# A change to a kernel

A Trainium2 kernel in Tile. Each change is traced through the code before it is run; then its result is given, and at the end why.

## The reference

~~~python
import numpy as np
import jax
import jax.numpy as jnp
def _softmax(x, axis=-1):
    return jax.nn.softmax(x, axis=axis)
def _gelu(x):
    return jax.nn.gelu(x, approximate=True)
def _silu(x):
    return jax.nn.silu(x)
def _sigmoid(x):
    return jax.nn.sigmoid(x)
def _layernorm(x, axis=-1, eps=1e-5):
    m = jnp.mean(x, axis=axis, keepdims=True)
    v = jnp.var(x, axis=axis, keepdims=True)
    return (x - m) / jnp.sqrt(v + eps)
def _scatter_add(tgt, idx, src, axis=0):
    return tgt.at[idx].add(src)
def _segment_sum(src, seg, n):
    return jax.ops.segment_sum(src, seg, n)
kernel_name = 'mk_adj_ffn_d1_adj_256_b60fc5'
def setup_inputs(seed: int = 0):
    np.random.seed(seed)
    _w = jnp.asarray
    def _rec_inputs():
        import jax
        import jax.numpy as jnp
        _gk = jax.random.key(seed)
        x = -0.0005207 + 1.001 * jax.random.normal(jax.random.fold_in(_gk, 1), (4096, 256), jnp.float32)
        _w = (1.0 + jnp.arange(4096, dtype=jnp.float32)) ** -0.5
        _w = _w / _w.mean()
        _pij = jnp.clip(0.00195312 * _w[:, None] * _w[None, :], 0.0, 1.0)
        _a = jax.random.uniform(jax.random.fold_in(_gk, 2), (4096, 4096)) < _pij
        _a = jnp.logical_or(_a, jnp.eye(4096, dtype=bool))
        _af = _a.astype(jnp.float32)
        _af = _af * jax.random.uniform(jax.random.fold_in(_gk, 3), (4096, 4096), jnp.float32, 0.05, 1)
        adj = _af
        return x, adj
    x, adj = _rec_inputs()
    def _L0_gnn_setup():
        import jax, jax.numpy as jnp
        import numpy as np
        N, F, OUT = (8192, 256, 256)
        key = jax.random.key(seed)
        k1, k2, k3, k4 = jax.random.split(key, 4)
        features = jax.random.normal(k1, (N, F), dtype=jnp.float32)
        adj = jax.random.uniform(k2, (N, N), dtype=jnp.float32)
        gain = float(np.sqrt(2.0))
        b_n = gain * np.sqrt(6.0 / (F + F))
        neigh_W = jax.random.uniform(k3, (F, F), dtype=jnp.float32, minval=-b_n, maxval=b_n)
        b_l = gain * np.sqrt(6.0 / (2 * F + OUT))
        lin_W = jax.random.uniform(k4, (OUT, 2 * F), dtype=jnp.float32, minval=-b_l, maxval=b_l)
        return {'features': features, 'adj': adj, 'neigh_W': neigh_W, 'lin_W': lin_W}
    _L0_gnn_all = _L0_gnn_setup()
    _L0_gnn_in = {k: v for k, v in _L0_gnn_all.items() if k in ('neigh_W', 'lin_W', )}
    del _L0_gnn_all
    def _L0_ffn_setup():
        import jax, jax.numpy as jnp
        import numpy as np
        B, T, C = (64, 384, 256)
        NH, NKV = (4, 2)
        HD = C // NH
        NREP = NH // NKV
        NE, TOPK = (8, 2)
        HID = int(8 / 3 * C)
        EPS_RMS = 1e-06
        def _rope_tables(t_len):
            inv_freq = 1.0 / 10000.0 ** (np.arange(0, HD, 2, dtype=np.float32) / HD)
            t = np.arange(t_len, dtype=np.float32)
            freqs = np.outer(t, inv_freq)
            emb = np.concatenate([freqs, freqs], axis=-1)
            return (jnp.asarray(np.cos(emb)), jnp.asarray(np.sin(emb)))
        def _rotate_half(x):
            h = x.shape[-1] // 2
            return jnp.concatenate([-x[..., h:], x[..., :h]], axis=-1)
        def _rmsnorm(v, w):
            return v * jax.lax.rsqrt(jnp.mean(v * v, axis=-1, keepdims=True) + EPS_RMS) * w
        key = jax.random.key(seed)
        ks = jax.random.split(key, 10)
        s = lambda k, shape: jax.random.normal(k, shape, jnp.float32) * 0.02
        return {'x': jax.random.normal(ks[0], (B, T, C), jnp.float32), 'ln1_w': jnp.ones((C,), jnp.float32), 'ln2_w': jnp.ones((C,), jnp.float32), 'wq': s(ks[1], (NH * HD, C)), 'wk': s(ks[2], (NKV * HD, C)), 'wv': s(ks[3], (NKV * HD, C)), 'wo': s(ks[4], (C, C)), 'router_w': s(ks[5], (NE, C)), 'w1': s(ks[6], (NE, HID, C)), 'w2': s(ks[7], (NE, C, HID)), 'w3': s(ks[8], (NE, HID, C))}
    _L0_ffn_all = _L0_ffn_setup()
    _L0_ffn_in = {k: v for k, v in _L0_ffn_all.items() if k in ('ln1_w', 'ln2_w', 'wq', 'wk', 'wv', 'wo', 'router_w', 'w1', 'w2', 'w3', )}
    del _L0_ffn_all
    return {
        "x": x,
        "adj": adj,
        "L0_gnn_neigh_W": _L0_gnn_in["neigh_W"],
        "L0_gnn_lin_W": _L0_gnn_in["lin_W"],
        "L0_ffn_ln1_w": _L0_ffn_in["ln1_w"],
        "L0_ffn_ln2_w": _L0_ffn_in["ln2_w"],
        "L0_ffn_wq": _L0_ffn_in["wq"],
        "L0_ffn_wk": _L0_ffn_in["wk"],
        "L0_ffn_wv": _L0_ffn_in["wv"],
        "L0_ffn_wo": _L0_ffn_in["wo"],
        "L0_ffn_router_w": _L0_ffn_in["router_w"],
        "L0_ffn_w1": _L0_ffn_in["w1"],
        "L0_ffn_w2": _L0_ffn_in["w2"],
        "L0_ffn_w3": _L0_ffn_in["w3"],
    }
def reference(x, adj, L0_gnn_neigh_W, L0_gnn_lin_W, L0_ffn_ln1_w, L0_ffn_ln2_w, L0_ffn_wq, L0_ffn_wk, L0_ffn_wv, L0_ffn_wo, L0_ffn_router_w, L0_ffn_w1, L0_ffn_w2, L0_ffn_w3):
    import jax
    import jax.numpy as jnp
    def _L0_gnn_ref(features, adj, neigh_W, lin_W):
        import jax, jax.numpy as jnp
        import numpy as np
        N, F, OUT = (8192, 256, 256)
        h = features @ neigh_W.T
        deg = adj.sum(axis=1, keepdims=True) + 1.0
        h = adj @ h / deg
        z = jnp.concatenate([features, h], axis=-1) @ lin_W.T
        return z
    def _L0_ffn_ref(x, ln1_w, ln2_w, wq, wk, wv, wo, router_w, w1, w2, w3):
        import jax, jax.numpy as jnp
        import numpy as np
        B, T, C = (64, 384, 256)
        NH, NKV = (4, 2)
        HD = C // NH
        NREP = NH // NKV
        NE, TOPK = (8, 2)
        HID = int(8 / 3 * C)
        EPS_RMS = 1e-06
        def _rope_tables(t_len):
            inv_freq = 1.0 / 10000.0 ** (np.arange(0, HD, 2, dtype=np.float32) / HD)
            t = np.arange(t_len, dtype=np.float32)
            freqs = np.outer(t, inv_freq)
            emb = np.concatenate([freqs, freqs], axis=-1)
            return (jnp.asarray(np.cos(emb)), jnp.asarray(np.sin(emb)))
        def _rotate_half(x):
            h = x.shape[-1] // 2
            return jnp.concatenate([-x[..., h:], x[..., :h]], axis=-1)
        def _rmsnorm(v, w):
            return v * jax.lax.rsqrt(jnp.mean(v * v, axis=-1, keepdims=True) + EPS_RMS) * w
        Bx, Tx, Cx = x.shape
        h = _rmsnorm(x, ln1_w)
        q = (h @ wq.T).reshape(Bx, Tx, NH, HD).transpose(0, 2, 1, 3)
        k = (h @ wk.T).reshape(Bx, Tx, NKV, HD).transpose(0, 2, 1, 3)
        v = (h @ wv.T).reshape(Bx, Tx, NKV, HD).transpose(0, 2, 1, 3)
        cos, sin = _rope_tables(Tx)
        cos, sin = (cos[None, None], sin[None, None])
        q = q * cos + _rotate_half(q) * sin
        k = k * cos + _rotate_half(k) * sin
        k = jnp.repeat(k, NREP, axis=1)
        v = jnp.repeat(v, NREP, axis=1)
        scores = jnp.einsum('bhtd,bhsd->bhts', q, k) / jnp.sqrt(jnp.float32(HD))
        causal = jnp.tril(jnp.ones((Tx, Tx), dtype=bool))
        scores = jnp.where(causal[None, None], scores, jnp.float32(-1e+30))
        att = jax.nn.softmax(scores, axis=-1)
        y = jnp.einsum('bhts,bhsd->bhtd', att, v).transpose(0, 2, 1, 3).reshape(Bx, Tx, Cx)
        x = x + y @ wo.T
        flat = _rmsnorm(x, ln2_w).reshape(-1, Cx)
        probs = jax.nn.softmax(flat @ router_w.T, axis=-1)
        tp, ti = jax.lax.top_k(probs, TOPK)
        tp = tp / (jnp.sum(tp, axis=-1, keepdims=True) + 1e-09)
        weights = jnp.sum(tp[..., None] * jax.nn.one_hot(ti, NE, dtype=flat.dtype), axis=1)
        out = jnp.zeros_like(flat)
        for e in range(NE):
            hh = jax.nn.silu(flat @ w1[e].T) * (flat @ w3[e].T)
            out = out + weights[:, e:e + 1] * (hh @ w2[e].T)
        return x + out.reshape(Bx, Tx, Cx)
    x = x + _L0_gnn_ref(_layernorm(x, axis=-1), adj, L0_gnn_neigh_W, L0_gnn_lin_W)
    x = x + _L0_ffn_ref((_layernorm(x, axis=-1))[None], L0_ffn_ln1_w, L0_ffn_ln2_w, L0_ffn_wq, L0_ffn_wk, L0_ffn_wv, L0_ffn_wo, L0_ffn_router_w, L0_ffn_w1, L0_ffn_w2, L0_ffn_w3)[0]
    return x
~~~

## The kernel

This version passes the check below. Parts that the changes do not touch are left out, as marked.

~~~python
from contextlib import ExitStack
from itertools import cycle
import concourse.bass as bass
import concourse.tile as tile
from concourse import mybir
from concourse.masks import make_identity, make_causal_mask
from concourse._compat import with_exitstack
F32 = mybir.dt.float32
I32 = mybir.dt.int32
SP = mybir.EngineType.SP
AF = mybir.ActivationFunctionType
ALU = mybir.AluOpType
AX = mybir.AxisListType
PSUM = bass.MemoryType.PSUM
P = 128
N = 4096
C = 256
NB = 8
TB = 4
NH, NKV, HD = 4, 2, 64
# ... lines 21 to 23 left out
NF = 5
TAIL = HID - NF * P
# ... lines 26 to 31 left out
GR = 256
SM = 128
NA = -((NE * (GR - 1) - 2 * (N - 512)) // GR)
NW = -((NE * (GR - 1) - 2 * N) // GR)
# ... lines 36 to 41 left out
    g for _, g in sorted(
        ((g - first + 0.5) / (end - first), g)
        for first, end in ((ALONE, NW - LAST), (NW, NM)) for g in range(first, end)
    )
] + list(range(NW - LAST, NW)) + list(range(NM, NG))
PADS = 512 + SM
REG = N + SM
ROW = C + 1 + NE
# ... lines 50 to 70 left out
):
    nc = tc.nc
    ctx.enter_context(tc.manual_schedule())
    const = ctx.enter_context(tc.tile_pool(name="const", bufs=1))
    ident = const.tile([P, P], F32, name="ident")
    make_identity(nc, ident)
# ... lines 77 to 82 left out
    ones = const.tile([P, P], F32, name="ones")
    nc.gpsimd.memset(ones, 1.0)
# ... lines 85 to 107 left out
    res = [
# ... lines 109 to 112 left out
    qT = [
# ... lines 114 to 116 left out
    mv = [const.tile([P, TB, 2], F32, name=f"mv{b}") for b in range(NB)]
    rstd = [const.tile([P, TB, 1], F32, name=f"rstd{b}") for b in range(NB)]
    both = [const.tile([P, TB, 1], F32, name=f"both{b}") for b in range(NB)]
# ... lines 120 to 122 left out
    def stats(pool, b, tiles=range(TB)):
        st = pool.tile([P, TB, nc.vector.BN_STATS_DIM], F32, tag="st", name=f"st_{b}_{tiles[0]}")
        for t in tiles:
            nc.vector.bn_stats(st[:, t, :], res[b][:, t, :])
        for t in tiles:
            nc.vector.bn_aggr(mv[b][:, t, :], st[:, t, :])
    def power(dst, src, scale, eps):
        nc.gpsimd.tensor_scalar(dst, src, scale, eps, op0=ALU.mult, op1=ALU.add)
        nc.gpsimd.tensor_tensor(dst, dst, half[:, 0 : dst.shape[1]], op=ALU.pow)
    BOTH = (1.0 + EPS_RMS, EPS_LN * EPS_RMS)
    def normed(dst, b, t, scale):
        nc.vector.tensor_scalar(
            dst, res[b][:, t, :], mv[b][:, t, 0:1], scale, op0=ALU.subtract, op1=ALU.mult
        )
    kv_scope = ExitStack()
    kvp = kv_scope.enter_context(tc.tile_pool(name="kv", bufs=1))
    kT = [kvp.tile([P, 512], F32, name=f"kT{b}") for b in range(NB)]
    vv = [kvp.tile([P, TB, NKV * HD], F32, name=f"vv{b}") for b in range(NB)]
    def ratio(pool, b):
        r = pool.tile([P, TB, 1], F32, tag="ratio", name=f"ratio_{b}")
        nc.vector.reciprocal(r, both[b])
        nc.vector.tensor_mul(r, r, rstd[b])
        return r
    def rotated(pool, b, t, hT, pj, ro, r2, cs, sn, unscale):
        for c in range(2):
            nc.tensor.matmul(
                pj[:, 0 : QK + NE], hT[:, c, t * P : (t + 1) * P], wqkv_sb[:, c, 0 : QK + NE],
                start=(c == 0), stop=(c == 1),
            )
        nc.scalar.activation(
            first_lg[b][:, t, :], pj[:, QK : QK + NE], AF.Copy, scale=unscale[:, t]
        )
        qk = pj[:, 0:QK].rearrange("p (h s d) -> p h s d", s=2, d=HD // 2)
# ... lines 156 to 169 left out
        nc.vector.tensor_reduce(nm, sq, AX.X, ALU.add)
        nc.vector.tensor_max(norms, norms, nm.rearrange("p h o -> p (h o)"))
    def heads(b, t, hT, ro, tr):
        rof = ro.rearrange("p h s d -> p (h s d)")
        trf = tr.rearrange("p a b i -> p (a b) i")
        for c in range(2):
            nc.tensor.matmul(
                trf[:, 3, :], hT[:, c, t * P : (t + 1) * P], wqkv_sb[:, c, QK + NE :],
                start=(c == 0), stop=(c == 1),
            )
        for m in range(3):
            nc.tensor.transpose(trf[:, m, :], rof[:, m * P : (m + 1) * P], ident)
        nc.scalar.copy(qT[b][:, :, t * P : (t + 1) * P], trf[:, 0:2, :])
        nc.scalar.copy(kT[b][:, t * P : (t + 1) * P], trf[:, 2, :])
        nc.scalar.copy(vv[b][:, t, :], trf[:, 3, :])
    with (
        tc.tile_pool(name="gw", bufs=1) as gw,
        tc.tile_pool(name="adjs", bufs=3) as adjs,
        tc.tile_pool(name="gs", bufs=1) as gs,
        tc.tile_pool(name="gx", bufs=2) as gx,
        tc.tile_pool(name="g_tr", bufs=2, space=PSUM) as p_tr,
        tc.tile_pool(name="g_pj", bufs=2, space=PSUM) as p_pj,
        tc.tile_pool(name="g_acc0", bufs=2, space=PSUM) as p_acc0,
        tc.tile_pool(name="g_acc1", bufs=2, space=PSUM) as p_acc1,
    ):
        blocks = {}
        def load_x(b):
            nc.sync.dma_start(res[b], x_blocks[b])
        def load(n):
            if n < NB * NB:
                blocks[n] = adjs.tile([P, TB, 512], F32, tag="a", name=f"a_{n // NB}_{n % NB}")
                nc.sync.dma_start(blocks[n], adj[n // NB, n % NB])
        for h in range(2):
            some = slice(h * TB // 2, (h + 1) * TB // 2)
            nc.sync.dma_start(res[0][:, some], x_blocks[0][:, some])
# ... lines 205 to 214 stand in the diff
            load(n)
            load_x(4 + n)
        tables = {}
        def load_tables(b):
            for k, table, last_sb in (("cos", cos, cos_l), ("sin", sin, sin_l)):
                t = last_sb
                if b < NB - 1:
                    t = gx.tile([P, TB, HD // 2], F32, tag=k, name=f"{k}_{b}", bufs=1)
                nc.sync.dma_start(
                    t, table.rearrange("(b t p) d -> b p t d", t=TB, p=P)[b]
# ... lines 225 to 238 left out
        def scale_rest():
            for c in range(2):
                for at, end, ln in (
                    (0, QK, ln1_sb), (QK, QK + NE, ln2_sb), (QK + NE, 512 + NE, ln1_sb)
                ):
                    w = wqkv_sb[:, c, at:end]
                    nc.scalar.activation(w, w, AF.Copy, scale=ln[:, c : c + 1])
        def turn_wo():
            transposed_wo = qT[5][:, :, 0:C]
            tr = p_tr.tile([P, 2, 2, P], F32, tag="tr", name="tr_wo")
            for j in range(2):
                for c in range(2):
                    nc.tensor.transpose(
                        tr[:, c, j, :], wo_sb[:, j, c * P : (c + 1) * P], ident
                    )
            nc.scalar.copy(transposed_wo, tr.rearrange("p c j i -> p c (j i)"))
        def router_wo():
            transposed_wo = qT[5][:, :, 0:C]
            ps = p_pj.tile([P, 512], F32, tag="pj", name="p_wo")
# ... lines 258 to 261 left out
                        wqkv_sb[:, c, QK : QK + NE], start=(c == 0), stop=(c == 1),
                    )
            nc.scalar.copy(
                router_sb[:, :, 0:NE], ps[:, 0 : 2 * NE].rearrange("p (j e) -> p j e", j=2)
            )
        def fold():
            for c in range(2):
                pm = p_pj.tile([P, 512], F32, tag="pj", name=f"pm_{c}")
                for k in range(2):
                    nc.tensor.matmul(
# ... lines 272 to 327 stand in the diff
            a = blocks.pop(n)
            m = {
                f"A{r + 1}{k + 1}": a[:, 2 * k : 2 * k + 2, r * 2 * P : (r + 1) * 2 * P]
                for r in range(2) for k in range(2)
            }
            m["S1"], m["S2"], m["S4"] = sums_at[n % 2]
            m["S3"] = m["A21"]
            nc.vector.tensor_add(m["S1"], m["A21"], m["A22"])
            nc.vector.tensor_sub(m["S2"], m["S1"], m["A11"])
# ... lines 337 to 418 stand in the diff
                stats(gx, b)
                var = mv[b][:, :, 1:2]
# ... lines 421 to 433 stand in the diff
                    gx.tile([P, 6, 2, HD // 2], F32, tag=tag, name=f"{tag}_{b}_{t}", bufs=n)
                    for tag, n in (("ro", 2), ("r2", 1))
                )
                rotated(
                    gx, b, t, made["hT"], pj, ro, r2,
                    tables[b, "cos"][:, t, None, :], tables[b, "sin"][:, t, None, :],
                    made["ratio"],
                )
                made[t] = ro
# ... lines 443 to 454 stand in the diff
        idle = p_pj.tile([P, TB, P], F32, tag="pj", name="idle")
        for n in range(26):
            nc.tensor.transpose(idle[:, n % TB], ident, ident)
        fold()
        load(2)
        for b in range(6, NB):
# ... lines 461 to 466 stand in the diff
        steps = {jb: [] for jb in range(NB)}
        for jb in range(NB):
            for f, b in ((features, jb + 1), (turned_x, jb + 2), (halve, jb + 1), (scales_x, jb + 3)):
                if b < NB or f is halve:
                    steps[jb].append(lambda f=f, b=b: f(b))
        steps[3].append(load_rest)
# ... lines 473 to 480 stand in the diff
        tc.tile_pool(name="eg", bufs=1) as eg,
        tc.tile_pool(name="ex", bufs=2) as ex,
        tc.tile_pool(name="ax", bufs=2) as ax,
        tc.tile_pool(name="a_sc0", bufs=1, space=PSUM) as p_sc0,
        tc.tile_pool(name="a_sc1", bufs=1, space=PSUM) as p_sc1,
        tc.tile_pool(name="a_sc2", bufs=1, space=PSUM) as p_sc2,
# ... lines 487 to 493 stand in the diff
            sb, i = divmod(s, TB)
            off = i * P if sb == b else 0
            w = 512 - off
            ps = next(p_sc).tile([P, 2, 512], F32, tag="sc", name=f"sc_{b}_{p}_{s}")
            for j in range(2):
                hd = slice(j * HD, (j + 1) * HD)
                nc.tensor.matmul(
                    ps[:, j, :w], kT[sb][hd, i * P : (i + 1) * P], qT[b][hd, p, off:],
                    start=True, stop=True,
# ... lines 503 to 511 left out
        def totals(b, p, s):
            off = max(s - TB * b, 0) * P
            pt = probs[b, p, s]
            if s == 0:
                sums[b, p] = ax.tile([P, 2, 512], F32, tag="sum", name=f"sum_{b}_{p}")
                if b == 0:
                    nc.vector.tensor_copy(sums[b, p], pt)
                return
            before = probs[b, p, 0] if s == 1 and b else sums[b, p]
            nc.vector.tensor_add(
                sums[b, p][:, :, off:], before[:, :, off:], pt[:, :, : 512 - off]
            )
        def values(b, p, s):
            sb, i = divmod(s, TB)
            off = i * P if sb == b else 0
            pt = probs.pop((b, p, s))
            if s == 0:
                accs[b, p] = p_y.tile([P, 512], F32, tag="y", name=f"ya_{b}_{p}")
            for j in range(2):
                hd = slice(j * HD, (j + 1) * HD)
                nc.tensor.matmul(
                    accs[b, p][hd, off:], vv[sb][:, i, hd], pt[:, j, : 512 - off],
                    start=(s == 0), stop=(s == TB * b + TB - 1),
                )
        def unload(b, p):
            ys[b, p] = ax.tile([P, 512], F32, tag=f"yT{p}", name=f"yT_{b}_{p}")
            nc.scalar.copy(ys[b, p], accs.pop((b, p)))
        def normalize(b, p):
            den = p_ms.tile([P, 512], F32, tag="ms", name=f"dn_{b}_{p}")
            total = sums.pop((b, p))
            for j in range(2):
                nc.tensor.matmul(
                    den[j * HD : (j + 1) * HD, :], ones[:, 0:HD], total[:, j, :],
# ... lines 545 to 547 left out
            nc.scalar.copy(rden, den)
            nc.vector.reciprocal(rden, rden)
            nc.vector.tensor_mul(ys[b, p], ys[b, p], rden)
        def inputs(b):
            row = ax.tile([P, TB, ROW], F32, tag="row", name=f"row_{b}")
            for t in range(TB):
                normed(row[:, t, 0:C], b, t, rstd[b][:, t])
# ... lines 555 to 565 left out
        def residual(b):
            nc.gpsimd.tensor_add(res[b], res[b], flats[b][:, :, 0:C])
            put = nc.sync.dma_start(acc_blocks[b], res[b])
            if b == ORDER[-1]:
                free(put, "first sums", "the tokens of the first groups are others")
                join(put, "last x")
        def squared(b, h):
            if h == 0:
                squares[b] = ax.tile([P, TB, 1], F32, tag="ss", name=f"ss_{b}")
            for t in range(2 * h, 2 * h + 2):
                nc.scalar.activation(
                    qT[b][:, 0, 0:C], flats[b][:, t, 0:C], AF.Square, accum_out=squares[b][:, t]
# ... lines 578 to 584 left out
        def logits(b):
            ps = p_ms.tile([P, P], F32, tag="ms", name=f"lgT_{b}")
            for c in range(2):
                for t in range(TB):
                    nc.tensor.matmul(
                        ps[32 * t : 32 * (t + 1), :], router_sb[:, c, :],
                        ys[b, c][:, t * P : (t + 1) * P],
                        start=(c == 0), stop=(c == 1), skip_group_check=True,
                        tile_position=(0, 32 * t),
                    )
            lgT = ax.tile([P, P], F32, tag="lgT", name=f"lgs_{b}", bufs=1)
            nc.scalar.copy(lgT, ps)
            picks[b] = lgT
        def weigh(b):
            ri, lgT = squares.pop(b), picks[b]
            lg = p_ms.tile([P, TB, 32], F32, tag="ms", name=f"lg_{b}")
            nc.tensor.transpose(lg.rearrange("p t e -> p (t e)"), lgT, ident)
# ... lines 602 to 608 left out
        def choose(b):
# ... lines 610 to 612 left out
            nc.vector.tensor_reduce(tot, pr, AX.X, ALU.add)
            nc.vector.reciprocal(tot, tot)
            nc.vector.tensor_mul(pr, pr, over(tot))
            def best(tag, but=None):
# ... lines 617 to 620 left out
                nc.vector.scalar_tensor_tensor(
                    cand, cand, float(2 * NE), experts, op0=ALU.mult, op1=ALU.add
# ... lines 623 to 641 left out
        def place(b):
# ... lines 643 to 660 left out
            for i, oh in ((0, oh1), (1, oh2)):
                at = small("r_cand", b)
# ... lines 663 to 719 left out
        def last_qkv():
            b, made = NB - 1, {}
            def scales():
# ... lines 723 to 726 left out
            def norm():
                made["h0"] = ax.tile([P, TB, ROW], F32, tag="row", name="h0_l")
# ... lines 729 to 732 left out
            def turned(h):
                tr = p_ms.tile([P, 2, 2, P], F32, tag="ms", name=f"tr_l{h}")
# ... lines 735 to 743 left out
            def rotate(t):
                pj = p_ms.tile([P, 512], F32, tag="ms", name=f"pq_l{t}")
                room = hTs[t % 2]
                ro, r2 = (
                    room.rearrange("p k i -> p (k i)")[:, k : k + 384].rearrange(
                        "p (h s d) -> p h s d", s=2, d=HD // 2
                    )
                    for k in (0, 384)
                )
                rotated(
                    ax, b, t, made["hT"], pj, ro, r2,
                    cos_l[:, t, None, :], sin_l[:, t, None, :], made["ratio"],
                )
                made[t] = ro
            def turn_heads(t):
                tr = p_ms.tile([P, 2, 2, P], F32, tag="ms", name=f"trq_l{t}")
                heads(b, t, made["hT"], made.pop(t), tr)
# ... lines 761 to 818 left out
        def make_table(b, whole, g0, n):
# ... lines 820 to 822 left out
            left = eg.tile([P, NE], F32, tag="left", name="left" + k)
# ... lines 824 to 826 left out
            more = eg.tile([P, NE, most], F32, tag="more", name="more" + k)
# ... lines 828 to 834 left out
            ends = eg.tile([P, NE], F32, tag="ends", name="ends" + k)
# ... lines 836 to 890 left out
        def write_pads():
            for e in range(NE):
                at = entry(pads_at[0:1, e : e + 1], e * REG + N - 512)
# ... lines 894 to 910 left out
        rows, hidden_of, inputs_of, expert_of = {}, {}, {}, {}
# ... lines 912 to 925 left out
        def load_rows(k):
            i = TURNS[k]
            n = halves(i)
            at = entry(table[0:1, 0, i : i + 1], NE * REG - (GR if i < NW else 0))
            r = ex.tile([P, HALF, ROW], F32, tag="rows", name=f"rows_{i}", bufs=5)
            get = nc.sync.dma_start(
# ... lines 932 to 937 left out
        def prepare(k, pool=p_y, tag="y"):
            i = TURNS[k]
            n = halves(i)
            tr = pool.tile([P, 2, n, P], F32, tag=tag, name=f"tx_{i}")
# ... lines 942 to 974 left out
            nc.vector.tensor_sub(m["T1"], m["G12"], m["G11"])
            nc.vector.tensor_sub(m["T3"], m["G22"], m["G12"])
            nc.vector.tensor_sub(m["T2"], m["G22"], m["T1"])
            nc.vector.tensor_sub(m["T4"], m["T2"], m["G21"])
            parts_of[k] = m
        def seven_products(k):
            i = TURNS[k]
            m = parts_of.pop(k)
            HC = C // 2
# ... lines 984 to 1000 left out
            u2 = u4 = c[0][:, 1]
            u3 = c[1][:, 1]
# ... lines 1003 to 1011 left out
        def hidden(k, step=None, behind=None):
# ... lines 1013 to 1015 left out
            hT = hTs[k % 2][:, :, 0:n]
            free_bank = k >= SEVEN[0]
            for q in range(0, NF + 1, 2):
# ... lines 1019 to 1026 left out
                both = 2 if q + 1 < NF else 1
# ... lines 1028 to 1045 left out
        def combine(k):
# ... lines 1047 to 1049 left out
            hT = hidden_of.pop(i)
# ... lines 1051 to 1076 left out
            for h in range(n):
# ... lines 1078 to 1087 left out
                at = bass.IndirectOffsetOnAxis(ap=r[:, h, C : C + 1].bitcast(I32), axis=0)
# ... lines 1089 to 1115 left out
        def at(n, steps):
            for fs in steps:
                if fs[0] is None:
                    fs = fs[1:]
# ... lines 1120 to 1129 left out
        ends = {}
# ... lines 1131 to 1134 left out
        end = 0
        for b in ORDER[:-1]:
# ... lines 1137 to 1139 left out
            end = at(start, after(b))
# ... lines 1141 to 1163 left out
        def step():
            for f in next(rest, []):
                f()
# ... lines 1167 to 1200 left out
):
    nc = tc.nc
    const = ctx.enter_context(tc.tile_pool(name="y_const", bufs=1))
    sb = ctx.enter_context(tc.tile_pool(name="y_sb", bufs=2))
    p_h = ctx.enter_context(tc.tile_pool(name="y_h", bufs=4, space=PSUM))
    p_y = ctx.enter_context(tc.tile_pool(name="y_y", bufs=2, space=PSUM))
    ident = const.tile([P, P], F32, name="y_ident")
# ... lines 1208 to 1223 left out
    for i in range(RARE):
        at = entry(table[0:1, 0, i : i + 1], NE * REG)
# ... lines 1226 to 1232 left out
        tr = p_y.tile([P, 2, P], F32, tag="y", name=f"y_tr_{i}")
# ... lines 1234 to 1239 left out
        hT = sb.tile([P, NF + 1, P], F32, tag="hT", name=f"y_hT_{i}")
# ... lines 1241 to 1260 left out
        for q in range(NF + 1):
            rows = slice(0, P) if q < NF else slice(T0, T0 + TAIL)
# ... lines 1263 to 1272 left out
        number = sb.tile([P, 1], F32, tag="number", name=f"y_number_{i}")
# ... lines 1274 to 1307 left out
):
    nc = tc.nc
    const = ctx.enter_context(tc.tile_pool(name="z_const", bufs=1))
    ident = const.tile([P, P], F32, name="z_ident")
# ... lines 1312 to 1325 left out
    res = [const.tile([P, TB, C], F32, name=f"z_res{b}") for b in range(NB)]
    qT = [const.tile([P, 2, 512], F32, name=f"z_qT{b}") for b in range(NB)]
    mv = [const.tile([P, TB, 2], F32, name=f"z_mv{b}") for b in range(NB)]
# ... lines 1329 to 1355 left out
    kvp = kv_scope.enter_context(tc.tile_pool(name="z_kv", bufs=1))
    kT = [kvp.tile([P, 512], F32, name=f"z_kT{b}") for b in range(NB)]
    vv = [kvp.tile([P, TB, NKV * HD], F32, name=f"z_vv{b}") for b in range(NB)]
    with (
        tc.tile_pool(name="z_gw", bufs=1) as gw,
        tc.tile_pool(name="z_adjs", bufs=4) as adjs,
        tc.tile_pool(name="z_gx", bufs=2) as gx,
        tc.tile_pool(name="z_g_acc", bufs=4, space=PSUM) as p_acc,
        tc.tile_pool(name="z_g_tr", bufs=2, space=PSUM) as p_tr,
        tc.tile_pool(name="z_g_pj", bufs=2, space=PSUM) as p_pj,
# ... lines 1366 to 1372 left out
        ml_sb = gw.tile([P, 2, 2 * C], F32, name="z_ml_sb")
# ... lines 1374 to 1389 left out
            pm = p_pj.tile([P, 512], F32, tag="pj", name=f"z_pm_{c}")
# ... lines 1391 to 1397 left out
        def transposed(src, dst, scale):
            for h in range(2):
                tr = p_tr.tile([P, 2, 2, P], F32, tag="tr", name="z_tr")
                for t in range(2):
                    for c in range(2):
                        nc.tensor.transpose(
                            tr[:, c, t, :], src[:, 2 * h + t, c * P : (c + 1) * P], ident
                        )
                cols = slice(h * 2 * P, (h + 1) * 2 * P)
                if scale is None:
                    nc.scalar.copy(dst[:, :, cols], tr.rearrange("p c t i -> p c (t i)"))
                else:
                    for c in range(2):
                        nc.scalar.activation(
                            dst[:, c, cols], tr[:, c].rearrange("p t i -> p (t i)"),
                            AF.Copy, scale=scale[:, c : c + 1],
                        )
# ... lines 1415 to 1419 left out
            fT = gx.tile([P, 2, 512], F32, tag="fT", name=f"z_fT_{b}")
# ... lines 1421 to 1423 left out
                pj = p_pj.tile([P, 512], F32, tag="pj", name=f"z_pf_{b}_{t}")
# ... lines 1425 to 1431 left out
        def aggregate(b):
            acc = [p_acc.tile([P, C + 1], F32, tag="acc", name=f"z_acc_{b}_{t}") for t in range(TB)]
            for jb in range(NB):
                a = adjs.tile([P, TB, 512], F32, tag="a", name=f"z_a_{b}_{jb}")
                nc.sync.dma_start(a, adj[b, jb])
                for jt in range(TB):
                    for t in range(TB):
                        nc.tensor.matmul(
                            acc[t], a[:, jt, t * P : (t + 1) * P], g[jb][:, jt, :],
                            start=(jb == 0 and jt == 0),
                            stop=(jb == NB - 1 and jt == TB - 1),
                        )
            for t in range(TB):
                deg = gx.tile([P, 2], F32, tag="deg", name=f"z_deg_{b}_{t}", bufs=4)
                nc.vector.tensor_scalar_add(deg[:, 0:1], acc[t][:, C : C + 1], 1.0)
                nc.vector.reciprocal(deg[:, 1:2], deg[:, 0:1])
                nc.vector.scalar_tensor_tensor(
                    res[b][:, t, :], acc[t][:, 0:C], deg[:, 1:2], res[b][:, t, :],
                    op0=ALU.mult, op1=ALU.add,
                )
        def qkv(b):
            layernorm_stats(gx, b)
            h0 = gx.tile([P, TB, C], F32, tag="f", name=f"z_h0_{b}")
            for t in range(TB):
                layernorm(h0[:, t, :], b, t)
            ri = rms_scale(gx, h0, b)
            for t in range(TB):
                nc.gpsimd.tensor_scalar(
                    h0[:, t, :], h0[:, t, :], ri[:, t : t + 1], None, op0=ALU.mult
                )
            hT = gx.tile([P, 2, 512], F32, tag="fT", name=f"z_hT_{b}")
            transposed(h0, hT, ln1_sb)
            for t in range(TB):
                pj = p_pj.tile([P, 512], F32, tag="pj", name=f"z_pq_{b}_{t}")
                for c in range(2):
                    nc.tensor.matmul(
                        pj, hT[:, c, t * P : (t + 1) * P], wqkv_sb[:, c, :],
                        start=(c == 0), stop=(c == 1),
                    )
                nc.scalar.copy(vv[b][:, t, :], pj[:, 384:512])
                qk = pj[:, 0:384].rearrange("p (h s d) -> p h s d", s=2, d=HD // 2)
                cs = cos_sb[:, b * TB + t, None, :]
                sn = sin_sb[:, b * TB + t, None, :]
                ro = gx.tile([P, 6, 2, HD // 2], F32, tag="ro", name=f"z_ro_{b}_{t}")
                r2 = gx.tile([P, 6, 2, HD // 2], F32, tag="r2", name=f"z_r2_{b}_{t}")
                nc.vector.tensor_mul(
                    ro.rearrange("p h s d -> p (h s) d"),
                    qk.rearrange("p h s d -> p (h s) d"),
                    cs.to_broadcast([P, 12, HD // 2]),
                )
                for s in range(2):
                    nc.vector.tensor_mul(
                        r2[:, :, s, :], qk[:, :, 1 - s, :], sn.to_broadcast([P, 6, HD // 2])
                    )
                nc.gpsimd.tensor_sub(ro[:, :, 0, :], ro[:, :, 0, :], r2[:, :, 0, :])
                nc.gpsimd.tensor_add(ro[:, :, 1, :], ro[:, :, 1, :], r2[:, :, 1, :])
                tr = p_tr.tile([P, 2, 2, P], F32, tag="tr", name=f"z_trq_{b}_{t}")
                rof = ro.rearrange("p h s d -> p (h s d)")
                trf = tr.rearrange("p a b i -> p (a b) i")
                for m in range(3):
                    nc.tensor.transpose(trf[:, m, :], rof[:, m * P : (m + 1) * P], ident)
                nc.scalar.copy(qT[b][:, :, t * P : (t + 1) * P], trf[:, 0:2, :])
                nc.vector.tensor_copy(kT[b][:, t * P : (t + 1) * P], trf[:, 2, :])
# ... lines 1495 to 1501 left out
    with (
        tc.tile_pool(name="z_sp", bufs=4) as sp,
# ... lines 1504 to 1565 left out
                tr = p_tr.tile([P, TB, P], F32, tag="tr", name=f"z_trp_{t}_{p}_{j}_{sb}")
# ... lines 1567 to 1605 left out
                tr = p_tr.tile([P, 2, 2, P], F32, tag="tr", name=f"z_try_{b}_{h}")
# ... lines 1607 to 1634 left out
                tr = p_tr.tile([P, 2, 2, P], F32, tag="tr", name=f"z_trf_{b}_{h}")
# ... lines 1636 to 1720 left out
            hT = ex.tile([P, NF + 1, 512], F32, tag="hT", name=f"z_hT_{e}_{b}")
# ... lines 1722 to 1763 left out
        before = None
# ... lines 1765 to 1849 left out
~~~

## The check

Each version is built for the chip and then run in the instruction-level simulator with its race detector on. The run must end, and the outputs must be finite and agree with the reference within bounds. A version can fail by a data race, a semaphore race, a deadlock, NaN or inf, wrong values, a read of memory that it has not written, or a refusal by the build. The simulator fills memory that was never written with NaN and refuses most reads of bytes that still belong to an earlier tile. Tile gives a tile its slot at its first write; tiles of one tag take their slots in the order in which the code first writes them, while other ready work may be reordered; a deadlock over slots is found when the kernel is built.

## Change 1, to the kernel above

~~~diff
--- before.py
+++ after.py
@@ -205,10 +205,9 @@
         wn_sb, l2_sb = qT[4][:, :, 0:C], qT[5][:, :, 0:C]
         nc.sync.dma_start(wn_sb, neigh_w.rearrange("(c p) o -> p c o", p=P))
         nc.scalar.dma_start(l2_sb, lin_t[C : 2 * C, :].rearrange("(c p) o -> p c o", p=P))
-        ml_sb = qT[6]
-        nc.scalar.dma_start(
-            ml_sb[:, :, C : 2 * C], lin_t[0:C, :].rearrange("(c p) o -> p c o", p=P)
-        )
+        m_sb = gw.tile([P, 2, C], F32, name="m_sb")
+        l1_sb = qT[6][:, :, 0:C]
+        nc.scalar.dma_start(l1_sb, lin_t[0:C, :].rearrange("(c p) o -> p c o", p=P))
         for b in range(1, 4):
             load_x(b)
         for n in range(2):
@@ -272,56 +271,59 @@
                         pm[:, :C], wn_sb[:, k, c * P : (c + 1) * P], l2_sb[:, k, :],
                         start=(k == 0), stop=(k == 1),
                     )
-                nc.scalar.copy(ml_sb[:, c, 0:C], pm[:, :C])
+                nc.scalar.copy(m_sb[:, c, :], pm[:, :C])
         G11, G12, G21, G22, T1, T2, T4 = range(7)
         T3 = G12
         HC = C // 2
-        g = [gw.tile([P, 7, 2, HC + 1], F32, name=f"g{b}") for b in range(NB)]
+        g = [gw.tile([P, 7, 2, HC], F32, name=f"g{b}") for b in range(NB)]
         PRODUCTS = (
             (1, "A11", G11), (2, "A12", G21), (3, "S4", G22), (5, "S1", T1),
             (7, "S3", T3), (6, "S2", T2), (4, "A22", T4),
         )
-        AT = {
-            1: (0, 0, HC), 2: (0, HC, HC), 6: (0, 2 * HC, HC), 7: (0, 3 * HC, HC),
-            3: (1, 0, HC + 1), 5: (1, HC + 1, HC + 1), 4: (1, 2 * HC + 2, HC),
-        }
+        BY_BANK = [next(p for p in PRODUCTS if p[0] == number) for number in (1, 2, 6, 7, 5, 3, 4)]
+        AT = {number: divmod(n, 2) for n, (number, _, _) in enumerate(BY_BANK)}
         def transposed(src, dst):
             for h in range(2):
                 tr = p_tr.tile([P, 2, 2, P], F32, tag="tr", name="tr")
                 for t in range(2):
                     for c in range(2):
-                        nc.tensor.transpose(
-                            tr[:, c, t, :], src[:, 2 * h + t, c * P : (c + 1) * P], ident
-                        )
+                        nc.tensor.transpose(tr[:, c, t, :], src(2 * h + t, c), ident)
                 cols = slice(h * 2 * P, (h + 1) * 2 * P)
                 nc.scalar.copy(dst[:, :, cols], tr.rearrange("p c t i -> p c (t i)"))
-        inputs, turned = {}, {}
+        turned = {}
         def scales_x(b, at_a_time=TB):
             for t in range(0, TB, at_a_time):
                 some = slice(t, t + at_a_time)
                 stats(gx, b, range(TB)[some])
                 power(rstd[b][:, some], mv[b][:, some, 1:2], 1.0, EPS_LN)
-            nc.gpsimd.memset(g[b][:, G22 : T1 + 1, :, HC : HC + 1], 1.0)
         def normed_x(b, t):
-            if t == 0:
-                inputs[b] = gx.tile([P, TB, C], F32, tag="f", name=f"f_{b}", bufs=1)
-            normed(inputs[b][:, t, :], b, t, rstd[b][:, t])
+            i = t // 2 * 2
+            nc.vector.tensor_scalar(
+                g[b][:, i : i + 2, t % 2, :], res[b][:, t, :].rearrange("p (h c) -> p h c", h=2),
+                mv[b][:, t, 0:1], rstd[b][:, t], op0=ALU.subtract, op1=ALU.mult,
+            )
         def turned_x(b):
             turned[b] = qT[b % 4]
-            transposed(inputs.pop(b), turned[b])
+            transposed(lambda t, c: g[b][:, t // 2 * 2 + c, t % 2, :], turned[b])
+            part = [g[b][:, k] for k in range(7)]
+            nc.vector.tensor_sub(part[T1], part[G12], part[G11])
+            nc.vector.tensor_sub(part[T3], part[G22], part[G12])
+            nc.vector.tensor_sub(part[T2], part[G22], part[T1])
+            nc.vector.tensor_sub(part[T4], part[T2], part[G21])
         halves_of = {}
-        more = gs.tile([P, 3, 2, 2 * P], F32, name="more_sums")
+        more = gs.tile([P, 4, 2, 2 * P], F32, name="more_sums")
         sums_at = [
-            tuple(
-                t.rearrange("p (k i) -> p k i", k=2)
-                for t in (qT[NB - 1][:, 0], qT[NB - 1][:, 1], kT[NB - 1])
+            (
+                *(qT[NB - 1][:, c].rearrange("p (k i) -> p k i", k=2) for c in range(2)),
+                more[:, 3],
             ),
             (more[:, 0], more[:, 1], more[:, 2]),
         ]
-        rows_at = [
-            vv[NB - 1].rearrange("p (r h) c -> p r h c", r=2),
-            gs.tile([P, 2, 2, HC], F32, name="rows_sums"),
+        neighbours = [
+            kT[NB - 1].rearrange("p (r i) -> p r i", r=2),
+            vv[NB - 1].rearrange("p (r t) c -> p r (t c)", r=2),
         ]
+        all_s = gs.tile([P, 2, 2, 2 * P], F32, name="all_s")
         def halve(n):
             if n == NB * NB:
                 return
@@ -337,82 +339,107 @@
             nc.vector.tensor_sub(m["S4"], m["A12"], m["S2"])
             nc.vector.tensor_sub(m["S3"], m["A11"], m["A21"])
             halves_of[n] = m
+            jb = n % NB
+            for i, k in ((0, 2), (1, 0)):
+                if jb == 1:
+                    nc.gpsimd.tensor_add(all_s[:, i], sums_at[(n - 1) % 2][k], sums_at[n % 2][k])
+                elif jb > 1:
+                    nc.gpsimd.tensor_add(all_s[:, i], all_s[:, i], sums_at[n % 2][k])
+            if jb == NB - 1:
+                ends = all_s[:, :, 0, :]
+                nc.gpsimd.tensor_add(ends, ends, all_s[:, :, 1, :])
+                nc.gpsimd.tensor_add(ends[:, 0], ends[:, 0], ends[:, 1])
         def features(b):
             fT = turned.pop(b)
-            for t in range(TB):
-                pj = p_pj.tile([P, 512], F32, tag="pj", name=f"pf_{b}_{t}")
-                for c in range(2):
-                    nc.tensor.matmul(
-                        pj, fT[:, c, t * P : (t + 1) * P], ml_sb[:, c, :],
-                        start=(c == 0), stop=(c == 1),
-                    )
-                if b + 1 < NB:
-                    normed_x(b + 1, t)
-                i = t // 2 * 2
-                nc.scalar.copy(
-                    g[b][:, i : i + 2, t % 2, 0:HC], pj[:, 0:C].rearrange("p (h c) -> p h c", h=2)
-                )
-                nc.vector.tensor_add(res[b][:, t, :], res[b][:, t, :], pj[:, C : 2 * C])
-                if b == 0 and t == 1:
-                    halve(0)
-            part = [g[b][:, k, :, 0:HC] for k in range(7)]
-            nc.vector.tensor_sub(part[T1], part[G12], part[G11])
-            nc.vector.tensor_sub(part[T3], part[G22], part[G12])
-            nc.vector.tensor_sub(part[T2], part[G22], part[T1])
-            nc.vector.tensor_sub(part[T4], part[T2], part[G21])
+            for h in range(2):
+                pj = p_pj.tile([P, 2, C], F32, tag="pj", name=f"pf_{b}_{h}")
+                for t in range(2):
+                    for c in range(2):
+                        at = (2 * h + t) * P
+                        nc.tensor.matmul(
+                            pj[:, t, :], fT[:, c, at : at + P], l1_sb[:, c, :],
+                            start=(c == 0), stop=(c == 1),
+                        )
+                    if b + 1 < NB:
+                        normed_x(b + 1, 2 * h + t)
+                x1 = res[b][:, 2 * h : 2 * h + 2, :]
+                nc.vector.tensor_add(x1, x1, pj)
         def aggregate(b, steps):
             acc = [
-                [pool.tile([P, 512], F32, tag="acc", name=f"acc_{b}_{t}_{k}") for k in range(2)]
-                for t, pool in enumerate((p_acc0, p_acc1))
+                pool.tile([P, 2, 2 * P], F32, tag="acc", name=f"acc_{b}_{k}")
+                for k, pool in enumerate((p_acc0, p_acc0, p_acc1, p_acc1))
             ]
             for jb in range(NB):
                 if b:
                     halve(b * NB + jb + 1)
                 m = halves_of.pop(b * NB + jb)
-                order = [(p, t) for p in PRODUCTS for t in range(2)]
                 if jb == 0 and b:
                     load_tables(b - 1)
-                if jb == NB - 1 or b and jb == 0:
-                    order = [(p, t) for t in range(2) for p in PRODUCTS]
-                for i, ((number, left, right), t) in enumerate(order):
-                    bank, at, w = AT[number]
+                for i, (number, left, right) in enumerate(
+                    BY_BANK if jb in (0, NB - 1) else PRODUCTS
+                ):
+                    bank, at = AT[number]
                     for k in range(2):
                         nc.tensor.matmul(
-                            acc[t][bank][:, at : at + w], m[left][:, k, t * P : (t + 1) * P],
-                            g[jb][:, right, k, 0:w],
-                            start=(jb == 0 and k == 0 and number in (1, 3)),
+                            acc[bank][:, at, :], g[jb][:, right, k, :], m[left][:, k, :],
+                            start=(jb == 0 and k == 0 and at == 0),
                             stop=(jb == NB - 1 and k == 1),
                             skip_group_check=True,
                         )
-                    if i == 6:
+                    if i == 3:
                         for step in steps.get(jb, ()):
                             step()
+                for step in steps.get((jb, "end"), ()):
+                    step()
                 load(b * NB + jb + 3)
-            for t in range(2):
-                p = {
-                    number: acc[t][bank][:, at : at + HC] for number, (bank, at, w) in AT.items()
-                }
-                rows = rows_at[t]
-                deg = gx.tile([P, 2], F32, tag="deg", name=f"deg_{b}_{t}")
-                u2 = u4 = rows[:, 0, 1]
-                u3 = rows[:, 1, 1]
-                nc.scalar.copy(u2, p[1])
-                nc.vector.tensor_add(rows[:, 0, 0], u2, p[2])
-                nc.vector.tensor_add(u2, u2, p[6])
-                nc.vector.tensor_add(u3, u2, p[7])
-                nc.vector.tensor_add(u4, u2, p[5])
-                nc.vector.tensor_add(rows[:, 0, 1], u4, p[3])
-                nc.vector.tensor_sub(rows[:, 1, 0], u3, p[4])
-                nc.vector.tensor_add(rows[:, 1, 1], u3, p[5])
-                nc.vector.tensor_scalar_add(deg[:, 1:2], acc[t][1][:, 2 * HC + 1 : 2 * HC + 2], 1.0)
-                nc.vector.tensor_add(deg[:, 0:1], deg[:, 1:2], acc[t][1][:, HC : HC + 1])
+            p = {number: acc[bank][:, at, :] for number, (bank, at) in AT.items()}
+            u2 = u4 = neighbours[1][:, 0]
+            u3 = neighbours[1][:, 1]
+            nc.scalar.copy(u2, p[1])
+            nc.vector.tensor_add(neighbours[0][:, 0], u2, p[2])
+            nc.vector.tensor_add(u2, u2, p[6])
+            nc.vector.tensor_add(u3, u2, p[7])
+            nc.vector.tensor_add(u4, u2, p[5])
+            nc.vector.tensor_add(neighbours[1][:, 0], u4, p[3])
+            nc.vector.tensor_sub(neighbours[0][:, 1], u3, p[4])
+            nc.vector.tensor_add(neighbours[1][:, 1], u3, p[5])
+        def finish(b):
+            made = {}
+            def sums():
+                tr = p_tr.tile([P, 2, 2, P], F32, tag="tr", name=f"degT_{b}")
+                for t in range(TB):
+                    nc.tensor.matmul(
+                        tr[32 * t : 32 * (t + 1), 0, 0, :], ones[:, 0:32],
+                        all_s[:, t // 2, 0, t % 2 * P : (t % 2 + 1) * P],
+                        start=True, stop=True, skip_group_check=True, tile_position=(0, 32 * t),
+                    )
+                made["degT"] = gx.tile([P, P], F32, tag="degT", name=f"degs_{b}", bufs=1)
+                nc.scalar.copy(made["degT"], tr[:, 0, 0, :])
+            def degrees():
+                tr = p_tr.tile([P, 2, 2, P], F32, tag="tr", name=f"deg_{b}")
+                nc.tensor.transpose(tr[:, 0, 0, :], made["degT"], ident)
+                deg = made["deg"] = gx.tile([P, TB], F32, tag="deg", name=f"degr_{b}", bufs=1)
+                nc.vector.tensor_scalar_add(
+                    deg, tr[:, 0, 0, :].rearrange("p (t i) -> p t i", i=32)[:, :, 0], 1.0
+                )
                 nc.vector.reciprocal(deg, deg)
+            def linear():
                 for r in range(2):
-                    x1 = res[b][:, 2 * r + t, :]
-                    nc.vector.scalar_tensor_tensor(
-                        x1, rows[:, r].rearrange("p h c -> p (h c)"), deg[:, r : r + 1], x1,
-                        op0=ALU.mult, op1=ALU.add,
-                    )
+                    pj = p_pj.tile([P, 2, C], F32, tag="pj", name=f"ph_{b}_{r}")
+                    for t in range(2):
+                        for c in range(2):
+                            nc.tensor.matmul(
+                                pj[:, t, :], neighbours[c][:, r, t * P : (t + 1) * P],
+                                m_sb[:, c, :], start=(c == 0), stop=(c == 1),
+                            )
+                    for t in range(2):
+                        i = 2 * r + t
+                        x1 = res[b][:, i, :]
+                        nc.vector.scalar_tensor_tensor(
+                            x1, pj[:, t, :], made["deg"][:, i : i + 1], x1,
+                            op0=ALU.mult, op1=ALU.add,
+                        )
+            return sums, degrees, linear
         def qkv(b):
             made = {}
             def scales():
@@ -421,13 +448,18 @@
                 power(both[b], var, *BOTH)
                 power(rstd[b], var, 1.0, EPS_LN)
             def norm():
-                made["h0"] = gx.tile([P, TB, C], F32, tag="f", name=f"h0_{b}", bufs=1)
+                made["h0"] = [
+                    t.rearrange("p (t c) -> p t c", t=2)
+                    for t in (kT[b], vv[b].rearrange("p t c -> p (t c)"))
+                ]
                 for t in range(TB):
-                    normed(made["h0"][:, t, :], b, t, both[b][:, t])
+                    normed(made["h0"][t // 2][:, t % 2, :], b, t, both[b][:, t])
                 made["ratio"] = ratio(gx, b)
             def turn():
                 made["hT"] = qT[b]
-                transposed(made["h0"], made["hT"])
+                transposed(
+                    lambda t, c: made["h0"][t // 2][:, t % 2, c * P : (c + 1) * P], made["hT"]
+                )
             def rotate(t):
                 pj = p_pj.tile([P, 512], F32, tag="pj", name=f"pq_{b}_{t}")
                 ro, r2 = (
@@ -443,12 +475,12 @@
             def turn_heads(t):
                 tr = p_tr.tile([P, 2, 2, P], F32, tag="tr", name=f"trq_{b}_{t}")
                 heads(b, t, made["hT"], made.pop(t), tr)
-            return {
-                0: [scales], 1: [norm], 2: [turn], 3: [lambda: rotate(0)], 4: [lambda: rotate(1)],
-                5: [lambda: turn_heads(0), lambda: rotate(2)],
-                6: [lambda: turn_heads(1), lambda: rotate(3)],
-                7: [lambda: turn_heads(2), lambda: turn_heads(3)],
-            }
+            turns = [lambda t=t: turn_heads(t) for t in range(TB)]
+            rotates = [lambda t=t: rotate(t) for t in range(TB)]
+            return [
+                [scales], [norm], [turn], [rotates[0]], [turns[0], rotates[1]],
+                [turns[1], rotates[2]], [rotates[3]], [turns[2], turns[3]],
+            ]
         scales_x(0, TB // 2)
         for t in range(TB):
             normed_x(0, t)
@@ -461,6 +493,7 @@
             load_x(b)
         scales_x(1)
         turned_x(0)
+        halve(0)
         features(0)
         turned_x(1)
         scales_x(2)
@@ -473,8 +506,17 @@
         for jb, f in ((5, scale_rest), (6, turn_wo), (7, router_wo)):
             steps[jb].append(f)
         aggregate(0, steps)
+        behind = []
         for b in range(1, NB):
-            aggregate(b, qkv(b - 1))
+            sums, degrees, linear = finish(b - 1)
+            steps = {0: [sums, *behind], (0, "end"): [degrees, linear]}
+            *amid, behind = qkv(b - 1)
+            for jb, fs in enumerate(amid):
+                steps[jb + 1] = fs
+            aggregate(b, steps)
+        sums, degrees, linear = finish(NB - 1)
+        for step in (sums, *behind, degrees, linear):
+            step()
         load_tables(NB - 1)
     with (
         tc.tile_pool(name="sp", bufs=9) as sp,
@@ -487,7 +529,7 @@
         tc.tile_pool(name="a_y", bufs=1, space=PSUM) as p_y,
         tc.tile_pool(name="a_ms", bufs=1, space=PSUM) as p_ms,
     ):
-        p_sc = cycle((p_sc0, p_sc1, p_sc2))
+        p_sc = cycle((p_sc0, p_sc2, p_sc1))
         probs, sums, accs, ys, flats, chosen, squares, picks = ({} for _ in range(8))
         puts = []
         def scores(b, p, s):
~~~

### Trace

1. The diff in order.
 - Weights: `ml_sb` becomes `m_sb` (new, `gw`, 2048 bytes) and `l1_sb` in `qT[6][:, :, 0:C]`.
 - `fold` copies into `m_sb`.
 - `g` loses its ones column; `BY_BANK` and `AT` place seven products in four PSUM banks, at most two per bank.
 - `transposed` takes a function as its source; `normed_x` writes `g`; `turned_x` forms T1 to T4.
 - `sums_at` moves from `kT[7]` to `more[:, 3]`; `neighbours` takes `kT[7]` and `vv[7]`; `all_s` is new.
 - `halve` adds up row sums in `all_s` on GpSimd.
 - `features` adds only f·L1; `aggregate` makes transposed products; `finish` returns `sums`, `degrees`, `linear`.
 - `qkv` keeps h0 in `kT[b]` and `vv[b]`, and returns a list of steps.
 - The driver reschedules these; `p_sc` cycles in another order.

2. Weights. `fold` writes `m_sb` for c = 0 and 1 before any `linear` reads it. `l1_sb` is loaded by DMA, and `turned` cycles only through `qT[0..3]`, so `qT[6]` keeps it through `features(7)` in aggregate(0). Algebra: f·L1 + (adj·f/deg)·M equals the reference, since M is the product of the two weights. This closes.

3. Space. `g` goes from 57792 to 57344 bytes (−448); `m_sb` +2048; `more` +2048; `rows_sums` −2048; `all_s` +4096; tag `f` −4096; `degT` +512; `deg` unchanged at 16. The net is about +2.1 KB per partition. The total cannot be formed from the printed lines.

4. Is `g` right when it is read? `normed_x(b, t)` writes parts i = t//2*2 and i+1, sub-index t%2, as [128, 2, 128], with the matching view of `res`. `turned_x` transposes G12 first, then forms T1, then overwrites G12 with T3 = G22 − G12, then T2 and T4. No product reads G12 itself. `features(b)` runs `normed_x(b+1)` before `turned_x(b+1)` in the prologue, and the same holds in steps (`features(jb+1)` then `turned_x(jb+2)`). Closed.

5. PSUM accumulation. `BY_BANK` order 1, 2, 6, 7, 5, 3, 4 gives (0,0), (0,1), (1,0), (1,1), (2,0), (2,1), (3,0). At jb = 0 that order is used, so `start` with `at == 0` and k = 0 comes first in each bank. The Trainium skill's PSUM page states that such a matmul clears the bits of the whole bank and that a later matmul without the flag overwrites where the bit is clear. Product 2 at k = 0 therefore overwrites its half, and k = 1 adds. Each tile is 2·256·4 = 2048 bytes, one bank; with the four pools at two buffers each there are 8 banks. Closed.

6. Recombination. C11 = P1+P2, U2 = P1+P6, U3 = U2+P7, U4 = U2+P5, C12 = U4+P3, C21 = U3−P4, C22 = U3+P5. `u2` shares `neighbours[1][:, 0]`, and `u3` is taken before `u4` overwrites it. Each Vector instruction has one PSUM input. The products are [feature, row], so `linear` uses `neighbours[c][:, r, t*P:...]` as the stationary operand, with matching shapes. Closed.

7. The row sums as arithmetic. S4 = A12 − S2 = A11 + A12 − S1, so the upper half is S4 + S1 and the lower half is S1. `((0, 2), (1, 0))` stores S4 in `all_s[:, 0]` and S1 in `all_s[:, 1]`; at jb = 7 the two k parts are folded and the lower is added to the upper. The formula is right as long as `all_s` is read while it holds that block row.

8. When is `all_s` read, and what was written last? aggregate(0) runs `halve(jb+1)` by steps: `halve(1)` writes `all_s` first, `halve(7)` at jb = 6 completes it, and `halve(8)` at jb = 7 has 8 % 8 = 0 and leaves it alone. Then aggregate(1) begins: jb = 0, `if b: halve(b * NB + jb + 1)` is `halve(9)`. There 9 % 8 = 1, so `nc.gpsimd.tensor_add(all_s[:, i], sums_at[(n - 1) % 2][k], sums_at[n % 2][k])` replaces both halves of `all_s` with the first two blocks of block row 1. Only afterwards, inside the product loop at `if i == 3`, does `steps[0] = [sums, *behind]` run, and its `sums` belongs to `finish(0)`.

9. Does something keep the old sums? `finish` captures no copy: `sums` names `all_s[:, t // 2, 0, ...]` when called. `all_s` is one tile in `gs`, allocated once, with no second slot. Dependencies follow the written order, so the TensorE matmul waits for the GpSimd write of `halve(9)` and reads the new bytes. The ordering is sound, hence no race, but the content is wrong on every schedule.

10. Middle and last trips. For b = 4, aggregate(4) runs `halve(33)`, 33 % 8 = 1, before `sums` of `finish(3)`; the fault is the same. For the last block, `halve(64)` returns at once, and `sums` of `finish(7)` runs after aggregate(7) with `all_s` from `halve(63)` intact. So blocks 0 to 6 take wrong degrees and block 7 a right one.

11. Size of the error. Block 0 uses, for its upper rows, the ones-sum of an unfolded S4 half from block row 1: a difference that can be negative, over a few of the columns. For its lower rows it gets part of another row's sum. `degrees` adds 1 and inverts. The neighbour term of 3584 of 4096 rows is scaled by an unrelated number, finite unless the sum meets −1 exactly.

12. Remaining places. `norm` puts h0 in `kT[b]`/`vv[b]`; `turn` moves it to `qT[b]` before `heads` writes K and V. `ro` has two slots: ro 0 is turned with `rotates[1]`, ro 1 with `rotates[2]`, and ro 2 and 3 wait in `behind`, so no third is needed. `load_tables(b-1)` comes after `rotates[3]` of block b−2. The `sums` matmul writes 32 partitions per column tile at (0, 32t), all 128 in total, before `degT` is copied. `degrees` takes one column of each 32. `neighbours` is rewritten only at the end of the next aggregate, after `linear`. These close.

13. Forecast. No printed line makes a refusal, hang or unwritten read certain. The overwrite of `all_s` by `halve(b*8+1)` before `sums` of block b−1 is certain and gives finite, wrong degrees for seven of eight blocks, so the comparison with the reference should fail.

Verdict before the run: it gives wrong values (chance of passing: 4 in 100).

### Result

The version gave wrong values.

~~~text
output 0 (4096, 256): relative error 1.669e+01 (under 2e-2 is asked for); farthest at (227, 104): 5385.52490234375 for -2.228891611099243
~~~

## Trying a fix

Step 8 found it: `halve(9)` refills `all_s` before `sums` of `finish(0)` reads it. Row 227 of output (4096, 256) lies in block 0, upper half, so error 1.669e+01 fits. `sums` must precede `halve(b * NB + 1)`; calling it before `aggregate(b, steps)` keeps both intact.

~~~diff
--- before.py
+++ after.py
@@ -510,5 +510,6 @@
         for b in range(1, NB):
             sums, degrees, linear = finish(b - 1)
-            steps = {0: [sums, *behind], (0, "end"): [degrees, linear]}
+            sums()
+            steps = {0: behind, (0, "end"): [degrees, linear]}
             *amid, behind = qkv(b - 1)
             for jb, fs in enumerate(amid):
~~~

`all_s` is complete after `halve(b * NB - 1)`, and `halve(b * NB)` leaves it alone, so `sums` now reads block b−1. The later GpSimd write waits for that read. The `tr` tiles keep their written order, `degT` keeps one slot, and no space is added. The remaining risk is a second fault hidden by the wrong degrees, or a rule in left-out lines; the traced algebra and slot counts speak against it. Chance of passing: 87 in 100.

The patched version passed the check.

The run confirms that calling `sums()` before `aggregate(b, steps)` lets the matmuls read a finished block row; the patched version was not run on a chip. The patch cures the fault. It gives up issuing these matmuls among the products of trip 0: they are now written ahead of that trip's first product. A second buffer for `all_s`, chosen by block, could mend it too, if 4096 more bytes per partition could be found.

## Why change 1 failed

A dependency follows the order in which the code writes its accesses: a read written after an overwrite is made to wait for the new bytes, so it is ordered and wrong, with no race to report. A chip would be harmed too: the code orders the overwrite before the read.

Before the change the degrees came from the ones column of `g`. They were accumulated in the same PSUM tiles as the products, and read at the end of the same `aggregate`, so no later `halve` could replace them.

The trace in hindsight. Step 8 decided it, with step 9 showing that `finish` keeps no copy and step 10 giving the middle and last trips; these hold. Recounted: the space change is −448 + 2048 + 2048 − 2048 + 4096 − 4096 + 512 = 2112 bytes per partition before padding, and 7 blocks of 512 rows give 3584. Step 3 could not form the space total; that the version was built and run settles it. The recombination in step 6 stands unchanged in the patched version, so the passing result there supports it.

To carry over. When a change accumulates into a single buffer per loop trip and moves its reader to a later step, run the producer's index by hand at the next trip's start and check that the reader comes before the first overwriting write.
